# A change to a kernel

A Trainium2 kernel in raw Bass. Each change is traced through the code before it is run; then its result is given, and at the end why.

## The inputs

The reference program's inputs, by name, type and shape:

~~~text
x: float32 [8, 256, 1024]
condB_codebook: float32 [8]
itok_B_2_6: int32 [8]
L0_cond_weight: float32 [1024, 1024]
L0_cond_scale_log: float32 [1024, 8, 1]
L0_cond_lora_A: float32 [64, 1024]
L0_cond_lora_B: float32 [1024, 64]
L1_cond_W_gate: float32 [2752, 1024]
L1_cond_W_up: float32 [2752, 1024]
L1_cond_W_down: float32 [1024, 2752]
L1_cond_A_gate: float32 [1, 16, 16, 1024]
L1_cond_B_gate: float32 [1, 16, 2752, 16]
L1_cond_A_up: float32 [1, 16, 16, 1024]
L1_cond_B_up: float32 [1, 16, 2752, 16]
L1_cond_A_down: float32 [1, 16, 16, 2752]
L1_cond_B_down: float32 [1, 16, 1024, 16]
~~~

## The kernel

This version passes the check below. Parts that the changes do not touch are left out, as marked.

~~~python
import concourse.bass as bass
from concourse import mybir
from contextlib import ExitStack
import numpy as np
def cond_resid_kernel(
    nc: bass.Bass,
    x: bass.AP,
    codebook: bass.AP,
    adapter: bass.AP,
    weight: bass.AP,
    scale_log: bass.AP,
    lora_A: bass.AP,
# ... lines 13 to 23 left out
):
# ... lines 25 to 30 left out
    P = 128
    NB, SEQ, D = x.shape
    TOK = NB * SEQ
    KD = D // P
    CH = 512
    NC = TOK // CH
# ... lines 37 to 39 left out
    NJ = -(-F1 // P)
    FH = F1 - (NJ - 1) * P
    NR = A_gate.shape[1]
    R = A_gate.shape[2]
    BR = NB * R
    CB = CH // SEQ
    CR = CB * R
    RL = lora_A.shape[0]
# ... lines 48 to 50 left out
    HALF = CH
# ... lines 52 to 75 left out
    def sem(name, stack):
        return stack.enter_context(nc.semaphore(name))
    with ctx:
# ... lines 79 to 85 left out
        st = ctx
        XBYTES = 7 * KD // 2 * CH * 4
        CBYTES = 2 * KD * CH * 4
        base = -(-nc.sbuf_base // 32) * 32
# ... lines 90 to 109 left out
        ident = place("ident", [P, P], f32, S0 + 77824)
        lb = place("lb", [P, 2, RL], f32, S0 + 78336)
        minus = place("minus", [P, P], f32r, S0 + 78848)
        lbT = place("lbT", [P, 2, P], f32r, S0 + 79360)
# ... lines 114 to 125 left out
        bank1 = pb("bank1")
        bankA = pb2("bankA")
        bank7 = pb("bank7")
        bank5 = pb("bank5")
        bankC = pb2("bankC")
        bankT = pb("bankT")
        bankD = [bank1[:, :], bank7[:, :]]
        bankW = [bankA[:, 0, :], bankA[:, 1, :]]
# ... lines 134 to 139 stand in the diff
        s_const = sem("s_const", st)
# ... lines 141 to 153 left out
        s_trL = sem("s_trL", st)
        s_lbhi = sem("s_lbhi", st)
        s_lblo = sem("s_lblo", st)
# ... lines 157 to 183 left out
        NIT = NC // 2 * NJ
        NM = 2 * NIT
        M1, M2, M3, M4, M5, M6, M7 = range(7)
        KH = KD // 2
        RING = 5
        def wait(eng, s, n):
            if n > 0:
                eng.wait_ge(s, n)
        def rows_of(j):
            return P if j < NJ - 1 else FH
# ... lines 194 to 204 left out
        ev = place("ev", [P, 2, 4, CH], f32, 2 * XBYTES)
# ... lines 206 to 217 left out
        tm = place("tm", [P, CH], f32, S0 + 60928)
# ... lines 219 to 227 left out
        at = aux("at", [P, KD, P], f32r, 0)
        tx = aux("tx", [2 * CR, CH], f32, 2)
        td_s = aux("td_s", [P, CH], f32, 0)
# ... lines 231 to 242 left out
        NL = 6
# ... lines 244 to 306 left out
        s_pd = sem("p1_pd", st)
        s_t = sem("p1_t", st)
        s_ev = sem("p1_ev", st)
        s_sg = sem("p1_sg", st)
        s_av = sem("p1_av", st)
# ... lines 312 to 314 left out
        s_as = sem("p1_as", st)
        s_a11 = sem("p1_a11", st)
        s_z = sem("p1_z", st)
        s_a22 = sem("p1_a22", st)
        s_a21 = sem("p1_a21", st)
        s_sst = [sem(f"p1_sst{i}", st) for i in range(4)]
# ... lines 321 to 330 left out
        s_tp = sem("p1_tp", st)
# ... lines 332 to 337 stand in the diff
        s_xts = sem("p1_xts", st)
# ... lines 339 to 346 left out
        MK = 5
# ... lines 348 to 353 left out
        with nc.Block() as block:
            @block.sync
            def _(sp):
# ... lines 357 to 376 left out
                def load_an(it):
                    h, j = it // NJ, it % NJ
                    wait(sp, s_ar, it)
                    for half in range(2):
                        for i in range(NI):
                            i_ = min(i, rows_of(j) // Q - 1)
                            sp.dma_start(an[i * Q:(i + 1) * Q, half, :, :],
                                         Ad_d[2 * h * CR:2 * (h + 1) * CR, f_at(half, j) + i_ * Q:f_at(half, j) + (i_ + 1) * Q]
                                         .rearrange("(t c) r -> c t r", t=2)).then_inc(s_an, 16)
                def store_bs(it, g):
                    wait(sp, s_bl, it + 1)
                    wait(sp, s_pd, 7 * (2 * (it - 1) + g + 1))
                    for t in range(2):
                        q = 2 * t + g
                        for blk in range(4):
                            src = bh[:, :].bitcast(f32) if blk < 2 else bt[:, :]
                            sp.dma_start(bs[blk * CR:(blk + 1) * CR, g, t, :].bitcast(f32),
                                         src[q * Q:(q + 1) * Q, :]).then_inc(s_bs[g], 16)
                def load_raw(c, o0, o1, s, signal):
                    sp.dma_start(xr[:, s, 0:o1 - o0, :], XR_d[c, o0:o1, :, :].rearrange("k p n -> p k n")).then_inc(signal, 16)
                def load_x(q):
                    s = XORD[q]
                    sp.wait_ge(s_pd, 7 * (NM // 2 - 1) + q + 1)
# ... lines 400 to 447 left out
                def store_s(it, n):
                    h, j = it // NJ, it % NJ
                    rows = rows_of(j)
                    sp.wait_ge(s_as, 4 * it + n + 1)
                    sp.dma_start(LT_d[(M5, M6, M3, M7)[n], h, j, 0:rows, :],
# ... lines 453 to 459 stand in the diff
                        sp.wait_ge(s_sst[(M5, M6, M3, M7).index(prod)], 16 * n)
                    else:
                        sp.wait_ge({M1: s_a11, M4: s_a22, M2: s_a21}[prod], 16 * n)
# ... lines 463 to 489 left out
                def load_lb(o):
                    rows = lora_B.rearrange("(i o r) c -> i o r c", i=NI, r=Q)[:, bass.ds(o, 1), :, :]
                    for twice in range(2):
                        sp.dma_start(lb[:, twice, :], rows.rearrange("i o r c -> i (o r) c")).then_inc(s_lb, 16)
# ... lines 494 to 513 left out
                sp.wait_ge(s_trL, 1)
                load_lb(1)
                sp.wait_ge(s_dq, 2)
# ... lines 517 to 524 stand in the diff
                    if o == 0:
# ... lines 526 to 580 left out
                for u in range(END):
                    mm, p, it, m = split(u)
                    if u in LFIRST or u in RFIRST:
                        sp.wait_ge(s_pd, u)
# ... lines 585 to 587 left out
                            load_r(0, k)
                    if p == 0:
                        if m == 0 and it > 0:
                            store_bs(it, 1)
                        if m == 1 and it + 1 < NIT:
                            store_bs(it + 1, 0)
                    if p == 3 and 0 <= mm + 2 < NM:
                        load_wn(mm + 2)
                    if 7 * (NM // 2 - 1) <= u < 7 * (NM // 2):
                        load_x(u - 7 * (NM // 2 - 1))
                    if mm == NM // 2 - 1 and p == 4:
                        load_at(1, 0)
                    if mm in (0, NM // 2) and p == 2:
                        load_at(mm // (NM // 2), 1)
                    if m == 0 and 0 <= it - 1 < NIT:
# ... lines 603 to 634 left out
                for n in range(NSTEP):
# ... lines 636 to 642 left out
                    if n == 9:
                        sp.wait_ge(s_bdst, 16 * 2 * KD)
                        for i in range(4):
                            sp.wait_ge(s_sst[i], 16 * NIT)
                        sp.wait_ge(s_a11, 16 * NIT)
                        sp.wait_ge(s_a22, 16 * NIT)
                        sp.wait_ge(s_a21, 16 * NIT)
                        sp.wait_ge(s_al, 4 * NIT)
                        for i in range(4):
                            sp.dma_start(bd[i * CR:(i + 1) * CR, :, :].bitcast(f32),
# ... lines 653 to 658 stand in the diff
                        store(r - 1, k // 2 - 1)
# ... lines 660 to 663 left out
            def _(gp):
                tt = nc.gpsimd.tensor_tensor
                def w_s12(mm):
                    rows = rows_of(mm // 2 % NJ)
                    gp.wait_ge(s_tr, 4 * mm + 3)
                    wait(gp, s_lo, 7 * (mm - 1) + 5)
                    tt(wsrc(S1, rows), wsrc(L21, rows), wsrc(L22, rows), ALU.add).then_inc(s_sum, 1)
                    gp.wait_ge(s_sum, 4 * mm + 1)
                    tt(wsrc(S2, rows), wsrc(S1, rows), wsrc(L11, rows), ALU.subtract).then_inc(s_sum, 1)
# ... lines 673 to 733 left out
                gp.affine_select(out=ident[:, :], in_=ident[:, :], compare_op=ALU.not_equal, fill=1.0,
                                 base=0, pattern=[[-1, P]], channel_multiplier=1).then_inc(s_const, 1)
                gp.wait_ge(s_gp, 2)
                mv = msk[:, :].rearrange("p (b j) -> p b j", b=CB)
                gp.affine_select(out=mv, in_=mv, compare_op=ALU.is_ge, fill=0.0,
                                 base=0, pattern=[[-R, CB], [-CR, 4]], channel_multiplier=1).then_inc(s_gp, 1)
                gp.wait_ge(s_gp, 3)
                gp.affine_select(out=mv, in_=mv, compare_op=ALU.is_ge, fill=0.0,
                                 base=R - 1, pattern=[[R, CB], [CR, 4]], channel_multiplier=-1).then_inc(s_const, 1)
# ... lines 743 to 785 left out
            def _(act):
# ... lines 787 to 793 left out
                def x_hi(h, q):
                    s = XORD[q]
                    if s in (R11, R21, R22):
                        act.wait_ge(s_x[q], 16 * (h + 1))
                        if h == 0 and s != R11:
                            act.wait_ge(s_last, 1 + (s == R22))
                    elif h == 0:
                        act.wait_ge(s_xsum, {T1: 1, T3: 2, T2: 3, T4: 4}[s])
                    else:
                        act.wait_ge(s_x[q], 16 + 16 * (s == T3))
                    for k in range(0, KH, 2):
                        ins = nc.scalar.copy(xh[:, s, k:k + 2, :], xr[:, s, k:k + 2, :])
                        ins.then_inc(s_xhi, 1)
# ... lines 807 to 829 left out
                def silu(it, n):
                    r = slice(0, rows_of(it % NJ))
                    act.wait_ge(s_ev, 4 * 2 * it + (1, 3, 4)[n])
                    q = (slice(0, 1), slice(3, 4), slice(1, 3))[n]
                    nc.scalar.activation(ev[r, 0, q, :], ev[r, 0, q, :], ACT.Silu).then_inc(s_sg, 1)
# ... lines 835 to 843 left out
                def r_hi(pi, k):
                    rows = rows_of(k)
                    act.wait_ge(s_r[k], 16 * (pi + 1))
                    nc.scalar.copy(qh[0:rows, k, :], ql[0:rows, k, :].bitcast(f32)).then_inc(s_rh, 1)
                def l_hi(n):
                    rows = rows_of(n % NJ)
                    act.wait_ge(s_l[n % NL], 16 * (n // NL + 1))
                    nc.scalar.copy(lh[0:rows, n % NL, :], ll[0:rows, n % NL, :].bitcast(f32)).then_inc(s_lh, 1)
                act.wait_ge(s_cb, 16 * (1 + NI))
                nc.scalar.activation(scale[:, :, :], scale[:, :, :], ACT.Exp).then_inc(s_exp, 1)
                def lb_hi(o):
# ... lines 855 to 861 stand in the diff
                def nat_lo(u, end):
# ... lines 863 to 865 left out
                    nc.scalar.copy(lxl[u // KD][:, u % KD, :], bankN[u % 2]).then_inc(s_loX, 1)
                def w_hi(o):
                    for kh in range(2):
                        act.wait_ge(s_trW, 2 * o + kh + 1)
                        nc.scalar.copy(lwh[o % 3][:, kh * TT:(kh + 1) * TT, :], bankW[kh].rearrange("p (k n) -> p k n", k=TT)).then_inc(s_hiW, 1)
# ... lines 871 to 891 left out
                nc.scalar.copy(la[0:RL, :], qsum[0:RL, :]).then_inc(s_lahi, 1)
                act.wait_ge(s_const, 2)
                nc.scalar.activation(minus[:, :], ident[:, :], ACT.Copy, scale=-1.0).then_inc(s_neg1, 1)
# ... lines 895 to 897 left out
                lb_hi(1)
                w_hi(0)
                nat_hi(XFIRST)
# ... lines 901 to 915 stand in the diff
                    out_x1(TURN[o - 1, 3])
# ... lines 917 to 931 left out
                x_hi(0, 3)
                for u in range(END):
                    mm, p, it, m = split(u)
                    r = slice(0, rows_of(it % NJ))
                    live = 0 <= mm < NM
                    if 0 <= u + RING - 1 < 7 * NM:
# ... lines 938 to 945 stand in the diff
                    if m == 0 and p == 5:
                        if it + 1 < NIT:
                            b_hi(it + 1)
                    if live and m == 1 and p == 4:
                        act.wait_ge(s_ar, it + 1)
                        wait(act, s_tdm, 4 * it)
                        wait(act, s_z, 1)
                        for t in range(2):
                            ins = nc.scalar.copy(ad[:, :, t, t, 0, :], ar[:, :, t, :])
                        ins.then_inc(s_adh, 1)
                    if live and p == 0:
                        act.wait_ge(s_pd, u + 1)
                        wait(act, s_ev, 4 * (mm - 1) + 1)
# ... lines 959 to 968 stand in the diff
                        if x_[0] == "l":
                            l_hi(int(x_[1:]))
                        else:
                            r_hi(0, int(x_[1:]))
                nres = 0
                act.wait_ge(s_pd, 7 * NM)
# ... lines 975 to 996 left out
            def _(dve):
# ... lines 998 to 1011 left out
                def lo(v):
# ... lines 1013 to 1015 left out
                    dv.tensor_tensor(rl[:, v % RING, 0:KH * rows], wsrc(RSRC[p], rows),
                                     rh[:, v % RING, 0:KH * rows].bitcast(f32), ALU.subtract).then_inc(s_lo, 1)
                def x_lo(h, q):
                    s = XORD[q]
                    if h == 0:
                        dve.wait_ge(s_xsum, {R11: 1, T3: 2, T2: 4, T1: 3, R21: 4, R22: 3, T4: 4}[s])
                    for k in range(0, KH, 2):
# ... lines 1023 to 1028 stand in the diff
                        wait(dve, s_bs[g], 128 * n)
                    dv.transpose(bt[:, :], bn[:, :, :].rearrange("p a r -> p (a r)")).then_inc(s_bt, 1)
                def b_sub(n):
                    dve.wait_ge(s_bt, 2 * n + 1)
                    b = rows_of(n % NJ)
                    dv.tensor_tensor(bt[2 * CR:4 * CR, 0:b], bt[2 * CR:4 * CR, 0:b], bt[2 * CR:4 * CR, b:2 * b],
                                     ALU.subtract).then_inc(s_bt, 1)
                def b_lo(n):
                    dve.wait_ge(s_bh, n + 1)
                    dv.scalar_tensor_tensor(out=bt[:, :].bitcast(f32r), in0=bt[:, :], scalar=SCALE1,
                                            in1=bh[:, :].bitcast(f32), op0=ALU.mult, op1=ALU.subtract).then_inc(s_bl, 1)
                def x_sum(n):
# ... lines 1041 to 1052 left out
                    elif n > 0:
                        dve.wait_ge(s_xsum, 1)
                    dv.tensor_tensor(r[out_], r[a], r[b], ALU.subtract).then_inc(s_xsum, 1)
                def a_lo(n):
                    it, q = n // 4, n % 4
                    r = slice(0, rows_of(it % NJ))
# ... lines 1059 to 1065 stand in the diff
                        dve.wait_ge(s_atst, 16 * KD)
                        dve.wait_ge(s_bdst, 16 * 2 * KD)
                    if h == 1 and t == 0:
                        for i in range(4):
                            dve.wait_ge(s_dst[i], 16 * 5)
                        for i in range(3):
                            dve.wait_ge(s_raw[i], 16 * 5)
                    if t > 0:
                        dve.wait_ge(s_ts, 2 * h + 1)
                    then(dv.tensor_copy(tx[:, :], b[2 * CR:4 * CR, :]))
                    then(dv.tensor_tensor(tx[:, :], b[0:2 * CR, :], tx[:, :], ALU.add))
                    for i in range(CB):
                        part = tx[:, i * SEQ:(i + 1) * SEQ]
                        ins = dv.tensor_scalar(part, part, half_of[0:2 * CR, i:i + 1], None, ALU.mult)
                    then(ins)
                    block = [slice(i * CR, (i + 1) * CR) for i in range(4)]
                    for i in range(4):
                        ins = dv.tensor_copy(ts[block[i], t, i % 2, :], tx[block[i % 2], :])
                    then(ins)
                    for i in range(4):
                        g = (i + 1) % 2
# ... lines 1087 to 1117 stand in the diff
                def dn_tr(rd, b):
                    r = slice(0, rows_of(rd))
                    dve.wait_ge(s_dn, 16 * (2 * 4 * rd + (b // 2 + 1) * (rows_of(rd) // Q)))
                    wait(dve, s_dst[(0, 1, 3, 2)[b]], 16 * rd)
                    if rd == 5:
                        dve.wait_ge(s_tdst, 32)
                    if rd == 0:
                        dve.wait_ge(s_ts, 2)
# ... lines 1126 to 1179 left out
                settle(dv.tensor_tensor(t(4), t(4), t(5), ALU.min))
# ... lines 1181 to 1187 stand in the diff
                    def after(n):
                        dve.wait_ge(s_dq, base + n)
                    def grouped(a):
                        return a.rearrange("p (g n) -> p g n", g=GR)
                    def per_group(a):
                        return a[:, o, :, None].to_broadcast([P, GR, D // GR])
# ... lines 1194 to 1203 left out
                        return dv.tensor_scalar(buf[i % 3], nrm, thr[:, i:i + 1], step[:, i:i + 1], ALU.is_gt, ALU.mult)
# ... lines 1205 to 1210 stand in the diff
                    for i in range(2, NT):
                        if i + 1 < NT:
                            after(max(7, 2 * i + 1))
# ... lines 1214 to 1219 stand in the diff
                    after(n + 1)
                    chain(dv.tensor_tensor(qb, qa, nrm, ALU.add))
# ... lines 1222 to 1230 left out
                    for i in range(NI):
                        q = slice(i * Q, (i + 1) * Q)
                        dg = eff[q, i * DI + o * Q:i * DI + (o + 1) * Q]
                        ins = dv.tensor_tensor(dg, dg, ident[q, q], ALU.add)
                    chain(ins)
# ... lines 1236 to 1242 stand in the diff
                        dv.tensor_tensor(lwl[o % 3][:, kh * TT:(kh + 1) * TT, :], bankW[kh].rearrange("p (k n) -> p k n", k=TT),
                                         lwh[o % 3][:, kh * TT:(kh + 1) * TT, :].bitcast(f32), ALU.subtract).then_inc(s_loW, 1)
                def adapters_lo(o):
                    dve.wait_ge(s_at, 4 * o + 2)
                    dve.wait_ge(s_bd, 2 * o + 1)
                    for g in range(2):
                        dv.tensor_tensor(at_st[:, :, (2 + g) * CR:(3 + g) * CR],
                                         bankM[:, g * P:(g + 1) * P].rearrange("p (c n) -> p c n", c=NC),
                                         at_st[:, :, g * CR:(g + 1) * CR].bitcast(f32), ALU.subtract).then_inc(s_at, 1)
                    dv.scalar_tensor_tensor(out=bd_lo[:, :], in0=bankM[:, 2 * P:3 * P], scalar=SCALE1, in1=bd_hi[:, :],
                                            op0=ALU.mult, op1=ALU.subtract).then_inc(s_bd, 1)
# ... lines 1254 to 1268 stand in the diff
                b_tr(0)
                b_sub(0)
                lo(1)
                adapters_lo(KD - 1)
# ... lines 1273 to 1280 left out
                for u in range(END):
                    mm, p, it, m = split(u)
                    r = slice(0, rows_of(it % NJ))
                    if 0 <= u + RING - 2 < 7 * NM:
                        lo(u + RING - 2)
                    for n in range(4):
# ... lines 1287 to 1301 stand in the diff
                    if m == 0 and 0 <= it + 1 < NIT:
# ... lines 1303 to 1309 left out
                    if m == 1 and 0 <= it < NIT:
                        if p == 3:
                            dve.wait_ge(s_an, 128 * (it + 1))
                            dve.wait_ge(s_ev, 4 * mm + 1)
# ... lines 1314 to 1321 left out
                    for rd in range(NJ):
# ... lines 1323 to 1327 left out
                        if (mm, p) == (m0, 6):
# ... lines 1329 to 1364 stand in the diff
                            dve.wait_ge(s_ev, 4 * mm + (1, 3, 4)[n])
                            dve.wait_ge(s_sg, 3 * it + n + 1)
                            dv.tensor_tensor(e[:, q, :], e[:, q, :], ev[r, 0, q, :], ALU.mult).then_inc(s_av, 1)
                    for x_ in SPLIT.get(u, ()):
                        if x_[0] == "l":
                            l_lo(int(x_[1:]))
# ... lines 1371 to 1373 left out
                dve.wait_ge(s_pd, 7 * NM)
                for n in range(NSTEP):
# ... lines 1376 to 1381 left out
                        r_lo(0, n + 6)
# ... lines 1383 to 1390 stand in the diff
                        while nres < res_before(r) + RES_RUN[r] * (k + 1) // NJ:
# ... lines 1392 to 1395 left out
            @block.tensor
# ... lines 1397 to 1434 stand in the diff
                def td(n):
                    it, q = n // 4, n % 4
                    h, j = it // NJ, it % NJ
                    rows = rows_of(j)
                    half, t = ((0, 0), (1, 1), (0, 1), (1, 0))[q]
                    pe.wait_ge(s_ad, it + 1)
                    pe.wait_ge(s_ah, n + 1)
# ... lines 1442 to 1448 stand in the diff
                def td_at(u, at_):
                    mm, p, it, m = split(u)
                    for q in range(4):
                        if 7 * m + p == at_[q] and 0 <= it - 1 < NIT:
                            td(4 * (it - 1) + q)
                def lb_group(o):
# ... lines 1455 to 1461 stand in the diff
                        pe.wait_ge(s_lalo, 1)
                    else:
                        pe.wait_ge(s_dq, QS * o)
                    for h in range(2):
                        for part in range(2):
                            last = te.matmul(bankD[h], lbT[:, part, :], la[:, h * HALF:(h + 1) * HALF],
                                             start=part == 0, stop=part == 1)
                    last.then_inc(s_delta, 1)
# ... lines 1470 to 1472 left out
                def nat_group(u):
# ... lines 1474 to 1480 left out
                    for tt in range(TT):
                        last = te.transpose(bankW[u % 2][:, tt * P:(tt + 1) * P], nat_tile(u, tt), ident[:, :])
# ... lines 1483 to 1496 left out
                def w_groups(o):
                    pe.wait_ge(s_dq, QS * (o + 1))
                    for kh in range(2):
# ... lines 1500 to 1503 left out
                        for k in range(TT):
                            last = te.transpose(bankW[kh][:, k * P:(k + 1) * P],
                                                eff[:, (kh * TT + k) * P:(kh * TT + k + 1) * P], ident[:, :])
                        last.then_inc(s_trW, 1)
                def adapters_tr(o):
# ... lines 1509 to 1512 left out
                    for g in range(3):
                        last = te.transpose(bankM[:, g * P:(g + 1) * P], abn[:, g, :], ident[:, :])
                    last.then_inc(s_trM, 1)
                def main(i):
# ... lines 1517 to 1522 stand in the diff
                        if c == 0 and k % TT == 0:
                            pe.wait_ge(s_loW, 2 * o + 1 + k // TT)
                        for n, (a, b) in enumerate(((lwh, lxh), (lwh, lxl), (lwl, lxh))):
                            last = te.matmul(bankY[i % 2], a[o % 3][:, k, :], b[c][:, k, :],
                                             start=(k == 0 and n == 0), stop=(k == KD - 1 and n == 2))
                        if k == KD - 1:
# ... lines 1529 to 1534 stand in the diff
                pe.wait_ge(s_neg1, 1)
# ... lines 1536 to 1539 left out
                lb_group(1)
                w_groups(0)
# ... lines 1542 to 1558 stand in the diff
                main(LAST0)
# ... lines 1560 to 1563 left out
                for u in range(0, 7 * NM):
                    mm, p, it, m = split(u)
                    special = mm in (0, NM // 2)
                    h = it // NJ
# ... lines 1568 to 1602 stand in the diff
                    adds = {M5: ((bd, 2 * h + 1, 1),), M2: ((bd, 2 * h, 0),), M4: ((bd, 2 * h + 1, 0),),
# ... lines 1604 to 1607 left out
                    for t in range(TT):
                        if k == 0:
# ... lines 1610 to 1616 stand in the diff
                        out_ = BANK2[r % 2][t]
                        for i, (a, b) in enumerate(((lh, qh), (lh, ql), (ll, qh))):
                            last = te.matmul(out_, a[0:rows, n % NL, tok], b[0:rows, k, :],
                                             start=(k == 0 and i == 0), stop=(k == NJ - 1 and i == 2 and not adds))
                        if k == NJ - 1:
                            for i, (b, c, half) in enumerate(adds):
                                w = bdn[:, h, :] if b is bdn else bd[:, c, half * CH:(half + 1) * CH]
                                last = te.matmul(out_, td2[:, c, tok], w, start=False, stop=i == len(adds) - 1)
                            last.then_inc(s_run, 1)
                    if k < NJ - 1:
                        last.then_inc(s_mm, 1)
# ... lines 1628 to 1647 left out
~~~

## The check

Each version is built for the chip and then run in the instruction-level simulator with its race detector on. The run must end, and the outputs must be finite and agree with the reference within bounds. A version can fail by a data race, a semaphore race, a deadlock, NaN or inf, wrong values, a read of memory that it has not written, or a refusal by the build. The simulator fills memory that was never written with NaN and refuses most reads of bytes that still belong to an earlier tile. The race detector takes semaphore waits and drains, with what follows from them, as order. Queue order serves between TensorE's matmuls and transposes, except in the row-tile case below; on another engine it does not order a compute instruction's write after an earlier compute instruction's read, whatever the distance. It also counts as data races, when nothing orders them, two engines on one PSUM bank and 32-partition quadrant, reads included; two matmuls from different row tiles of one tiling mode into one bank and quadrant; and two Pool instructions in which different Q7 cores both read or both write the same 16 partitions, the cores being counted from each operand's start partition. A wait on an engine's compute instruction covers its earlier compute instructions. Most reads of SBUF or PSUM bytes last written under another tensor's name are refused, padding included.

## Change 1, to the kernel above

~~~diff
--- before.py
+++ after.py
@@ -134,6 +134,8 @@
         bankY = [bank5[:, :], bankT[:, :]]
         bankM, bankL = bankC[:, 0, :], bankC[:, 1, :]
         bankN = [bankM, bankL]
+        def bankB(o):
+            return bankY[1] if o == 2 else bankL
         assert 2 * RL == P
         s_idx = sem("s_idx", st)
         s_gat0 = sem("s_gat0", st)
@@ -332,6 +334,7 @@
         s_tc = sem("p1_tc", st)
         s_ts = sem("p1_ts", st)
         s_mk = sem("p1_mk", st)
+        s_sl = sem("p1_sl", st)
         s_xtl = sem("p1_xtl", st)
         s_xsum = sem("p1_xsum", st)
         s_xt = sem("p1_xt", st)
@@ -453,7 +456,7 @@
                                  (s1a[:, :], s2a[:, :], s2a[:, :], ev[:, 1, 1, :])[n][0:rows, :]).then_inc(s_sst[n], 16)
                 def store_td(h):
                     for t in range(2):
-                        sp.wait_ge(s_mk, MK * (2 * h + t + 1))
+                        sp.wait_ge(s_mk, 2 * MK * h + (7, 10)[t])
                         sp.dma_start(TD_d[2 * h + t, :, :], td_mk[t][:, :].bitcast(f32)).then_inc(s_tdst, 16)
                 def lt_ready(prod, n):
                     if prod in (M5, M6, M3, M7):
@@ -517,8 +520,9 @@
                 load_weight(1)
                 for n in range(2, 2 * NC):
                     load_nat(n)
-                sp.wait_ge(s_trL, 2)
-                load_lb(2)
+                    if n == 5:
+                        sp.wait_ge(s_trL, 2)
+                        load_lb(2)
                 def block_of(a, o):
                     return a.rearrange("b (i k r) -> b k i r", i=NI, r=Q)[:, bass.ds(o, 1), :, :].rearrange("b k i r -> b (k i) r")
                 def load_adapters(o):
@@ -653,6 +657,7 @@
                                          BdT_d[i // 2].rearrange("(c r) d -> r c d", r=CR)).then_inc(s_bd, 16)
                     if n == 13:
                         store_td(1)
+                    if n == 19:
                         sp.wait_ge(s_tdst, 16 * NC)
                         sp.dma_start(td2[:, :, :].bitcast(f32), TD_d.rearrange("c p n -> p c n")).then_inc(s_td, 16)
                     if r - 1 in FINAL and k in (2, 4, 6, 8):
@@ -855,7 +860,7 @@
                     act.wait_ge(s_trL, o + 1)
                     if o > 0:
                         act.wait_ge(s_delta, o)
-                    nc.scalar.copy(lbT[:, 0, :], bankL[:, 0:P]).then_inc(s_lbhi, 1)
+                    nc.scalar.copy(lbT[:, 0, :], bankB(o)[:, 0:P]).then_inc(s_lbhi, 1)
                 def nat_hi(u):
                     act.wait_ge(s_trX, u + 1)
                     nc.scalar.copy(lxh[u // KD][:, u % KD, :], bankW[u % 2]).then_inc(s_hiX, 1)
@@ -901,15 +906,16 @@
                 for c in range(2):
                     for k in range(KD):
                         nat_lo(XFIRST + KD * c + k, NX)
+                        if c == 0 and k == 2:
+                            lb_hi(2)
                     out_x1(c)
-                lb_hi(2)
                 w_hi(1)
                 adapters_hi(0)
                 for o in range(1, KD - 1):
+                    if o + 2 < KD:
+                        lb_hi(o + 2)
                     out_x1(TURN[o, 0])
                     out_x1(TURN[o, 1])
-                    if o + 2 < KD:
-                        lb_hi(o + 2)
                     out_x1(TURN[o - 1, 2])
                     w_hi(o + 1)
                     adapters_hi(o)
@@ -938,8 +944,8 @@
                         hi(u + RING - 1)
                     if u <= 2:
                         x_hi(0, u + 4)
-                    if 7 * (NM // 2) - 4 <= u < 7 * (NM // 2) + 3:
-                        x_hi(1, u - 7 * (NM // 2) + 4)
+                    if 7 * (NM // 2) - 3 <= u < 7 * (NM // 2) + 4:
+                        x_hi(1, u - 7 * (NM // 2) + 3)
                     if live and m == 1 and p == 4:
                         a_hi(4 * it)
                     act_tail(u, (0, 3, 6))
@@ -959,10 +965,17 @@
                         if m == 0:
                             wait(act, s_ad, it)
                         nc.scalar.copy(tm[r, :], bank1[r, :]).then_inc(s_t, 1)
-                    if live and m == 0 and p in (3, 5):
-                        silu(it, p // 2 - 1)
-                    if live and m == 1 and p == 0:
-                        silu(it, 2)
+                    if it % NJ == 0:
+                        if (m, p) == (0, 6):
+                            silu(it, 0)
+                        if (m, p) == (1, 2):
+                            silu(it, 1)
+                            silu(it, 2)
+                    else:
+                        if live and m == 0 and p in (3, 5):
+                            silu(it, p // 2 - 1)
+                        if live and m == 1 and p == 0:
+                            silu(it, 2)
                     if live and m == 1 and p in (3, 5):
                         store_raw(it, p // 2 - 1)
                     for x_ in SPLIT.get(u, ()):
@@ -1023,6 +1036,39 @@
                         dve.wait_ge(s_xhi, 2 * (7 * h + q) + k // 2 + 1)
                         dv.tensor_tensor(xl[:, s, k:k + 2, :], xr[:, s, k:k + 2, :],
                                          xh[:, s, k:k + 2, :].bitcast(f32), ALU.subtract).then_inc(s_xlo, 1)
+                def take(mm, p):
+                    it, m = mm // 2, mm % 2
+                    r = slice(0, rows_of(it % NJ))
+                    e = ev[r, m, :, :]
+                    if mm in (0, NM // 2):
+                        dve.wait_ge(s_sl, 4 * (it // NJ) + {2: 1, 3: 1, 4: 3, 6: 4}[p])
+                        dve.wait_ge(s_pd, 7 * mm + p + 1)
+                    else:
+                        dve.wait_ge(s_pd, 7 * mm + p + 1)
+                    if p == 2:
+                        dve.wait_ge(s_t, mm + 1)
+                        if m == 1:
+                            wait(dve, s_a11, 16 * it)
+                            wait(dve, s_sst[3], 16 * it)
+                        else:
+                            wait(dve, s_av, 3 * it)
+                        dv.tensor_tensor(e[:, 0:2, :], bankA[r, :, :], tm[r, None, :].to_broadcast([r.stop, 2, CH]),
+                                         ALU.add).then_inc(s_ev, 1)
+                    if p == 3:
+                        if m == 1:
+                            wait(dve, s_a21, 16 * it)
+                            wait(dve, s_as, 4 * it)
+                        dve.wait_ge(s_ev, 4 * mm + 1)
+                        dv.tensor_tensor(e[:, 2, :], bank7[r, :], e[:, 1, :], ALU.add).then_inc(s_ev, 1)
+                    if p == 4:
+                        if m == 1:
+                            wait(dve, s_a22, 16 * it)
+                        dve.wait_ge(s_ev, 4 * mm + 2)
+                        dv.tensor_tensor(e[:, 1:4:2, :], bank5[r, None, :].to_broadcast([r.stop, 2, CH]), e[:, 1:3, :],
+                                         ALU.add).then_inc(s_ev, 1)
+                    if p == 6:
+                        dve.wait_ge(s_ev, 4 * mm + 3)
+                        dv.tensor_tensor(e[:, 1:3, :], bankC[r, :, :], e[:, 1:3, :], ALU.add).then_inc(s_ev, 1)
                 def b_tr(n):
                     dve.wait_ge(s_bn, 64 * (n + 1))
                     for g in range(2):
@@ -1059,7 +1105,7 @@
                     dve.wait_ge(s_ah, n + 1)
                     dv.tensor_tensor(al[r, :], ev[r, 1, (0, 3, 1, 2)[q], :], ah[r, :].bitcast(f32), ALU.subtract).then_inc(s_al, 1)
                 def make_ts(h, t):
-                    b = bankC[:, 1 - t, :]
+                    b = (bankC[:, 1, :], bank1[:, :])[t]
                     dve.wait_ge(s_tp, 2 * h + t + 1)
                     if h == 0 and t == 0:
                         stored(dve, NORD)
@@ -1087,31 +1133,35 @@
                         ins = dv.tensor_tensor(ts[block[i], t, g, :], tx[block[g], :], ts[block[g], t, g, :].bitcast(f32),
                                                ALU.subtract)
                     ins.then_inc(s_ts, 1)
-                def make_td(h, t):
-                    base = MK * (2 * h + t)
+                def take_td(h):
+                    base = 2 * MK * h
+                    rows = [slice(i * CR, (i + 1) * CR) for i in range(4)]
                     dve.wait_ge(s_tdm, 4 * NJ * (h + 1))
                     if h == 0:
                         dve.wait_ge(s_ts, 4)
                     else:
                         for i in range(4):
                             dve.wait_ge(s_dst[i], 16 * NJ)
+                    for t in range(2):
+                        dv.tensor_copy(td_s[rows[2 * t], :], bankT[rows[2 * t + 1], :]).then_inc(s_mk, 1)
+                    for t in range(2):
+                        mine = rows[2 * t]
+                        dve.wait_ge(s_mk, base + t + 1)
+                        dv.tensor_tensor(td_s[mine, :], bankT[mine, :], td_s[mine, :], ALU.add).then_inc(s_mk, 1)
+                def make_td(h, t):
+                    base = 2 * MK * h + 4 + 3 * t
                     rows = [slice(i * CR, (i + 1) * CR) for i in range(4)]
-                    mine, other = rows[2 * t], rows[2 * t + 1]
-                    if t > 0:
-                        dve.wait_ge(s_mk, base)
-                    dv.tensor_copy(td_s[mine, :], bankT[other, :]).then_inc(s_mk, 1)
-                    dve.wait_ge(s_mk, base + 1)
-                    dv.tensor_tensor(td_s[mine, :], bankT[mine, :], td_s[mine, :], ALU.add).then_inc(s_mk, 1)
-                    dve.wait_ge(s_mk, base + 2)
+                    mine = rows[2 * t]
+                    dve.wait_ge(s_mk, base)
                     for b in range(CB):
                         part = td_s[mine, b * SEQ:(b + 1) * SEQ]
                         ins = dv.tensor_scalar(part, part, half_of[mine, b:b + 1], None, ALU.mult)
                     ins.then_inc(s_mk, 1)
-                    dve.wait_ge(s_mk, base + 3)
+                    dve.wait_ge(s_mk, base + 1)
                     for i in (0, 2):
                         ins = dv.tensor_copy(td_mk[t][rows[i], :], td_s[mine, :])
                     ins.then_inc(s_mk, 1)
-                    dve.wait_ge(s_mk, base + 4)
+                    dve.wait_ge(s_mk, base + 2)
                     for i in (1, 3):
                         ins = dv.tensor_tensor(td_mk[t][rows[i], :], td_s[mine, :], td_mk[t][mine, :].bitcast(f32), ALU.subtract)
                     ins.then_inc(s_mk, 1)
@@ -1181,7 +1231,7 @@
                 settle(dv.tensor_tensor(t(6), t(6), t(5), ALU.max))
                 dve.wait_ge(s_exp, 1)
                 settle(dv.reciprocal(rscale[:, :, :].rearrange("p o g -> p (o g)"), scale[:, :, :].rearrange("p o g -> p (o g)")))
-                def quantise(o):
+                def quantise(o, mid, late):
                     base = QS * o
                     def chain(ins):
                         ins.then_inc(s_dq, 1)
@@ -1205,6 +1255,7 @@
                     chain(at_step(0))
                     chain(at_step(1))
                     chain(at_step(2))
+                    mid()
                     after(5)
                     chain(dv.scalar_tensor_tensor(out=qsum[:, :], in0=qa, scalar=cbt[:, 0:1], in1=qb,
                                                   op0=ALU.add, op1=ALU.add))
@@ -1214,6 +1265,7 @@
                             chain(at_step(i + 1))
                         after(2 * i + 3)
                         chain(dv.tensor_tensor(qsum[:, :], qsum[:, :], buf[i % 3], ALU.add))
+                    late()
                     n = QS - 6
                     after(n)
                     chain(dv.tensor_tensor(qa, qsum[:, :], nrm, ALU.subtract))
@@ -1236,7 +1288,7 @@
                     after(n + 6)
                 def lb_lo(o):
                     dve.wait_ge(s_lbhi, o + 1)
-                    dv.tensor_tensor(lbT[:, 1, :], bankL[:, 0:P], lbT[:, 0, :].bitcast(f32), ALU.subtract).then_inc(s_lblo, 1)
+                    dv.tensor_tensor(lbT[:, 1, :], bankB(o)[:, 0:P], lbT[:, 0, :].bitcast(f32), ALU.subtract).then_inc(s_lblo, 1)
                 def w_lo(o):
                     for kh in range(2):
                         dve.wait_ge(s_hiW, 2 * o + kh + 1)
@@ -1254,15 +1306,21 @@
                 dve.wait_ge(s_lahi, 1)
                 dv.tensor_tensor(la[RL:P, :], qsum[0:RL, :], la[0:RL, :].bitcast(f32), ALU.subtract).then_inc(s_lalo, 1)
                 lb_lo(0)
-                quantise(0)
+                quantise(0, lambda: None, lambda: None)
                 lb_lo(1)
-                w_lo(0)
+                def mid_of(o):
+                    w_lo(o - 1)
+                    if o == 1:
+                        lb_lo(2)
+                    else:
+                        adapters_lo(o - 2)
+                def late_of(o):
+                    if 1 < o < KD - 1:
+                        lb_lo(o + 1)
                 for o in range(1, KD):
-                    quantise(o)
-                    if o + 1 < KD:
-                        lb_lo(o + 1)
-                    w_lo(o)
-                    adapters_lo(o - 1)
+                    quantise(o, lambda: mid_of(o), lambda: late_of(o))
+                w_lo(KD - 1)
+                adapters_lo(KD - 2)
                 for n in range(4):
                     w_tr(0, n)
                 lo(0)
@@ -1287,15 +1345,12 @@
                         v = u + 7 - n
                         if v % 7 == 0 and 0 <= v // 7 < NM:
                             w_tr(v // 7, n)
+                    if mm in (0, NM // 2) and p == 3:
+                        make_ts(mm // (NM // 2), 0)
                     if u <= 3:
                         x_lo(0, u + 3)
-                    if 7 * (NM // 2) - 3 <= u < 7 * (NM // 2) + 4:
-                        x_lo(1, u - 7 * (NM // 2) + 3)
-                    if mm in (0, NM // 2):
-                        if p == 2:
-                            make_ts(mm // (NM // 2), 0)
-                        if p == 4:
-                            make_ts(mm // (NM // 2), 1)
+                    if 7 * (NM // 2) - 2 <= u < 7 * (NM // 2) + 5:
+                        x_lo(1, u - 7 * (NM // 2) + 2)
                     if m == 1 and p == 5 and 0 <= it < NIT:
                         a_lo(4 * it)
                     dve_tail(u, (1, 4, 7))
@@ -1329,36 +1384,23 @@
                             dn_tr(rd, B21)
                         if (mm, p) == (m0 + 1, 0):
                             dn_tr(rd, B22)
-                    if mm == NM // 2 + 1 and p in (3, 4):
-                        make_td(0, p - 3)
+                    if mm == NM // 2 + 1 and p == 3:
+                        take_td(0)
+                    if mm == NM // 2 + 1 and p in (4, 5):
+                        make_td(0, p - 4)
                     if 0 <= mm < NM:
                         e = ev[r, m, :, :]
-                        if p in (2, 3, 4, 6):
-                            dve.wait_ge(s_pd, u + 1)
-                        if p == 2:
-                            dve.wait_ge(s_t, mm + 1)
-                            if m == 1:
-                                wait(dve, s_a11, 16 * it)
-                                wait(dve, s_sst[3], 16 * it)
-                            else:
-                                wait(dve, s_av, 3 * it)
-                            dv.tensor_tensor(e[:, 0:2, :], bankA[r, :, :], tm[r, None, :].to_broadcast([r.stop, 2, CH]),
-                                             ALU.add).then_inc(s_ev, 1)
-                        if p == 3:
-                            if m == 1:
-                                wait(dve, s_a21, 16 * it)
-                                wait(dve, s_as, 4 * it)
-                            dve.wait_ge(s_ev, 4 * mm + 1)
-                            dv.tensor_tensor(e[:, 2, :], bank7[r, :], e[:, 1, :], ALU.add).then_inc(s_ev, 1)
-                        if p == 4:
-                            if m == 1:
-                                wait(dve, s_a22, 16 * it)
-                            dve.wait_ge(s_ev, 4 * mm + 2)
-                            dv.tensor_tensor(e[:, 1:4:2, :], bank5[r, None, :].to_broadcast([r.stop, 2, CH]), e[:, 1:3, :],
-                                             ALU.add).then_inc(s_ev, 1)
-                        if p == 6:
-                            dve.wait_ge(s_ev, 4 * mm + 3)
-                            dv.tensor_tensor(e[:, 1:3, :], bankC[r, :, :], e[:, 1:3, :], ALU.add).then_inc(s_ev, 1)
+                        if mm in (0, NM // 2):
+                            if p == 5:
+                                take(mm, 2)
+                                take(mm, 3)
+                            if p == 6:
+                                make_ts(mm // (NM // 2), 1)
+                        elif p in (2, 3, 4, 6):
+                            if mm in (1, NM // 2 + 1) and p == 2:
+                                take(mm - 1, 4)
+                                take(mm - 1, 6)
+                            take(mm, p)
                         if m == 1 and p in (2, 4, 6):
                             n = p // 2 - 1
                             q = (slice(0, 1), slice(3, 4), slice(1, 3))[n]
@@ -1383,8 +1425,10 @@
                     r_, k_ = (n - 2) // NJ, (n - 2) % NJ
                     if r_ % 2 == 1 and 0 < r_ // 2 + 1 < NRUN // 2:
                         r_lo(r_ // 2 + 1, k_)
-                    if n in (7, 8):
-                        make_td(1, n - 7)
+                    if n == 8:
+                        take_td(1)
+                    if n in (9, 10):
+                        make_td(1, n - 9)
                     if r > 0 and k in (0, 2, 4, 6):
                         evict(r - 1, k // 2)
                     if r < len(RES_RUN):
@@ -1397,38 +1441,39 @@
             def _(pe):
                 te = nc.tensor
                 OPND = (R11, T2, R21, T3, T1, T4, R22)
-                def product(u, ks, first, signal):
+                def product(u, signal):
                     mm, p, it, m = split(u)
                     rows = rows_of(it % NJ)
-                    last = None
-                    for k in ks:
+                    for k in range(KH):
                         cols = slice(k * rows, (k + 1) * rows)
                         for n, (a, b) in enumerate(((rh, xh), (rh, xl), (rl, xh))):
                             last = te.matmul(OUT[p][0:rows, :], a[:, u % RING, cols], b[:, OPND[p], k, :],
-                                             start=first and k == ks[0] and n == 0,
+                                             start=k == 0 and n == 0,
                                              stop=k == KH - 1 and n == 2 and p in (0, 1, 3))
                     if signal:
                         last.then_inc(s_pd, 1)
-                def lora(u):
+                def lora(u, signal):
                     mm, p, it, m = split(u)
                     h, rows = it // NJ, rows_of(it % NJ)
                     half, t = {2: (0, 0), 4: (1, 1), 5: (1, 0), 6: (0, 1)}[p]
                     pe.wait_ge(s_ts, 2 * h + t + 1)
                     pe.wait_ge(s_bs[m], 128 * (it + 1))
                     te.matmul(OUT[p][0:rows, :], bs[:, m, t, half * rows:(half + 1) * rows], ts[:, t, m, :],
-                              start=False, stop=True).then_inc(s_pd, 1)
+                              start=False, stop=True).then_inc(signal, 1)
                 def T(h, t):
                     if h == 0 and t == 0:
                         pe.wait_ge(s_bd, 2 * KD)
                     pe.wait_ge(s_atl, 16 * (2 * h + t + 1))
                     pe.wait_ge(s_xlo, 2 * (7 * h + (3 if t == 0 else 7)))
-                    if h == 1:
+                    if t == 1:
+                        pe.wait_ge(s_t, h * NM // 2 + 1)
+                    elif h == 1:
                         pe.wait_ge(s_ev, 4 * (NM // 2))
                     ops = ((R11, 0), (R21, KH)) if t == 0 else ((R11, 0), (T1, 0), (R22, KH))
                     for n, (s, k0) in enumerate(ops):
                         for k in range(KH):
                             for i, x_ in enumerate((xh, xl)):
-                                last = te.matmul(bankC[:, 1 - t, :], at[:, k0 + k, :], x_[:, s, k, :],
+                                last = te.matmul((bankC[:, 1, :], bank1[:, :])[t], at[:, k0 + k, :], x_[:, s, k, :],
                                                  start=(n == 0 and k == 0 and i == 0),
                                                  stop=(n == len(ops) - 1 and k == KH - 1 and i == 1))
                     last.then_inc(s_tp, 1)
@@ -1442,7 +1487,7 @@
                     pe.wait_ge(s_al, n + 1)
                     begin, end = j == 0 and q == 0, j == NJ - 1 and q == 3
                     if begin:
-                        wait(pe, s_mk, 2 * MK * h)
+                        wait(pe, s_mk, 4 * h)
                     lhs = ad[0:rows, half, t, :, :, :].rearrange("p s h n -> p (s h n)")
                     te.matmul(bankT[:, :], lhs, ah[0:rows, :], start=begin, stop=False)
                     te.matmul(bankT[:, :], lhs, al[0:rows, :], start=False, stop=end).then_inc(s_tdm, 1)
@@ -1455,7 +1500,7 @@
                     pe.wait_ge(s_lb, 32 * (o + 1))
                     if o > 0:
                         pe.wait_ge(s_lblo, o)
-                    te.transpose(bankL[:, 0:P], lb[:, :, :].rearrange("p t r -> p (t r)"), ident[:, :]).then_inc(s_trL, 1)
+                    te.transpose(bankB(o)[:, 0:P], lb[:, :, :].rearrange("p t r -> p (t r)"), ident[:, :]).then_inc(s_trL, 1)
                 def lora_delta(o):
                     pe.wait_ge(s_lblo, o + 1)
                     if o == 0:
@@ -1517,6 +1562,8 @@
                     o, c = ORDER[i]
                     if i >= 2:
                         pe.wait_ge(s_x1t, i - 1)
+                    if i == 1:
+                        pe.wait_ge(s_lblo, 3)
                     if o == 0:
                         pe.wait_ge(s_loX, KD * (c + 1))
                     for k in range(KD):
@@ -1529,6 +1576,10 @@
                             last.then_inc(s_main, 1)
                         if o == 0 and c < 2:
                             nat_step(XFIRST + KD * c + k, NX)
+                            if (c, k) == (0, 2):
+                                lb_group(2)
+                            if (c, k) == (1, 5):
+                                lora_delta(2)
                 pe.wait_ge(s_const, 2)
                 lb_group(0)
                 lora_delta(0)
@@ -1542,17 +1593,17 @@
                 lora_delta(1)
                 nat_group(XFIRST)
                 for o in range(KD - 1):
+                    if 0 < o < KD - 2:
+                        lb_group(o + 2)
                     main(TURN[o, 0])
                     main(TURN[o, 1])
                     if o == 0:
                         pe.wait_ge(s_loX, NX)
-                    if o + 2 < KD:
-                        lb_group(o + 2)
-                    if o > 0:
+                    else:
                         main(TURN[o - 1, 2])
+                        if o + 2 < KD:
+                            lora_delta(o + 2)
                     w_groups(o + 1)
-                    if o + 2 < KD:
-                        lora_delta(o + 2)
                     adapters_tr(o)
                     if o > 0:
                         main(TURN[o - 1, 3])
@@ -1568,35 +1619,36 @@
                     td_at(u, (0, 3, 6, 9))
                     if special and p == 2:
                         T(h, 0)
-                    if special and p == 4:
+                    if special and p == 6:
                         T(h, 1)
                     pe.wait_ge(s_lo, u + 1)
                     if special:
                         pe.wait_ge(s_xlo, 2 * (7 * h + p + 1))
+                        if p == 5:
+                            pe.wait_ge(s_tc, 8 * h + 2)
+                    if mm in (1, NM // 2 + 1) and p == 0:
+                        pe.wait_ge(s_tc, 8 * h + 6)
                     if p == 0:
                         wait(pe, s_t, mm)
                     else:
                         wait(pe, s_ev, 4 * (mm - 1) + (0, 1, 1, 2, 3, 4, 4)[p])
-                    if special and p in (5, 6):
-                        pe.wait_ge(s_ts, 2 * h + p - 4)
                     if u == 4:
                         pe.wait_ge(s_x1t, NORD)
-                    start = True
-                    if special and p in (3, 5):
-                        product(u, range(0, KH - 1), start, False)
-                        lora(u - 1)
-                        product(u, range(KH - 1, KH), False, p == 3)
+                    product(u, special or p in (0, 1, 3))
+                    if special:
                         if p == 5:
-                            lora(u)
-                    else:
-                        product(u, range(KH), start, p in (0, 1, 3))
-                        if p in (2, 4, 5, 6) and not (special and p in (2, 4)):
-                            lora(u)
+                            lora(u - 3, s_sl)
+                            lora(u, s_sl)
+                    elif p in (2, 4, 5, 6):
+                        lora(u, s_pd)
+                    if mm in (1, NM // 2 + 1) and p == 1:
+                        lora(u - 4, s_sl)
+                        lora(u - 2, s_sl)
                 for n in range(NSTEP):
                     r, k = n // NJ, n % NJ
                     prod, h, rows = PORD[r // 2], r % 2, rows_of(k)
-                    if n < 7:
-                        td_at(7 * NM + n, (0, 2, 4, 6))
+                    if n < 8:
+                        td_at(7 * NM + n, (1, 3, 5, 7))
                     pe.wait_ge(s_ll, n + 1)
                     if h == 0:
                         pe.wait_ge(s_rl, NJ * (r // 2) + k + 1)
@@ -1610,7 +1662,7 @@
                             if r == 0:
                                 pe.wait_ge((s_t, s_ev, s_ev, s_ev)[t], (NM, 4 * (NM - 1) + 1, 4 * (NM - 1) + 1, 4 * (NM - 1) + 2)[t])
                             elif r == 1:
-                                pe.wait_ge((s_ev, s_ev, s_ev, s_mk)[t], (4 * (NM - 1) + 3, 4 * NM, 4 * NM, 4 * MK)[t])
+                                pe.wait_ge((s_ev, s_ev, s_ev, s_mk)[t], (4 * (NM - 1) + 3, 4 * NM, 4 * NM, 2 * MK + 4)[t])
                             else:
                                 pe.wait_ge(s_ev2, TT * (r - 2) + t + 1)
                         tok = slice(t * P, (t + 1) * P)
~~~

### Trace

**Step 1, the hunks in order.**
- `bankB(o)`: bankT (`bankY[1]`) for o=2, else bankL. New semaphore `s_sl`.
- `store_td` waits 7 and 10. `load_lb(2)` moves inside the nat loads. The td2 load moves from n=13 to n=19.
- ACT: `lb_hi(2)` and later ones move earlier, `x_hi(1,·)` shifts by one u, and silu is re-timed when `it % NJ == 0`.
- DVE: `take` is factored out, `make_ts(h,1)` reads bank1, `make_td` is split into `take_td` (4 incs) and `make_td` (3 each), `quantise` gets mid/late hooks, and `x_lo(1,·)` shifts.
- PE: in special mm every product signals `s_pd`, and the LoRA matmuls come later and signal `s_sl`. T(h,1) goes to bank1 at p=6. td waits `4*h`. `lb_group`/`lora_delta` move. Tail td moves to steps 1, 3, 5, 7.

**Step 2, bankT for lb(2).** PE writes it after main(0)'s k=2, once `s_lblo` is at least 2. ACT `lb_hi(2)` waits for trL 3 and delta 2. DVE `lb_lo(2)` is in the middle of `quantise(1)`, behind `w_lo(0)`, which main(0) needs. Main(1), the next writer of bankT, has `pe.wait_ge(s_lblo, 3)`. `lora_delta(2)` waits for dq 2·QS, and nothing in `quantise(1)` needs main(1). There is no cycle here.

**Step 3, lb(3) onward.** `lb_group(3)` uses bankL after `pe.wait_ge(s_loX, NX)`. DVE `lb_lo(3)` is late in `quantise(2)`. `lora_delta(3)` waits for lblo 4 and dq 3·QS. The last trip is o=KD-3, giving index KD-1 on PE and ACT; DVE reaches it through `late_of(KD-2)`. The counts match. `w_lo` covers 0..KD-2 in mid hooks and KD-1 after; `adapters_lo` covers 0..KD-3, then KD-2, then KD-1.

**Step 4, mk counts.** For h=0, `take_td` gives 4, `make_td` t=0 ends at 7 and t=1 at 10, matching `(7, 10)[t]`. For h=1 the end of `take_td` is 14 = `2 * MK + 4`, the value that guards the bank in BANK2. td for h=1 begins after mk 4, when both halves of bankT have been read.

**Step 5, PSUM in special mm=0.** T(0,0) writes `bankC[:,1]` before p=2. `make_ts(0,0)` reads it in its first two operations. If `then` increments `s_tc` (its body is left out), p=5's wait for 2 covers both reads. T(0,1) writes bank1 after `s_t` 1, when ACT has copied it to tm. Product u=7 writes bank1 after `s_tc` 6, the two reads of `make_ts(0,1)`. OUT's printed lines do not show its mapping, but either half of bankC is free at p=5 or p=6.

**Step 6, progress through mm=0 and 1.** DVE at u=3 does `make_ts(0,0)`, then `x_lo(0,6)`, which T(0,1) needs at xlo 14. At u=5 `take(0,2)` waits for sl 1, from the LoRA after product 5. At u=6 comes `make_ts(0,1)`. At u=8 PE issues LoRA for u=4 and u=6 (sl 3, 4). DVE at u=9 does `take(0,4)`, `take(0,6)`, `take(1,2)`. Product 11 waits for ev 3, which is `take(0,4)`. This advances. Could `dn_tr(0,·)`, which waits for ts 2, now precede `make_ts(0,1)` on DVE? That depends on m0, in a left-out line.

**Step 7, silu without `live`.** If the u loop reached 7·NM+6, `silu(NIT,0)` would wait for s_ev 8·NIT+1, beyond the total of 8·NIT. END is left out. Nothing printed decides this.

**Step 8, who overwrites bs?** The LoRA matmul reads `bs[:, m, t, ...]`. The rewriter is SP:
`wait(sp, s_bl, it + 1)`, `wait(sp, s_pd, 7 * (2 * (it - 1) + g + 1))`, then DMAs into `bs[blk * CR:(blk + 1) * CR, g, t, :]`.
At SP u=7 (m=1, p=0, it=0) the call is `store_bs(1, 0)`. It waits for s_bl 2 and s_pd 7, and then writes g=0 for both t.

Before the change, s_pd 7 meant that the LoRA of mm=0, p=6 was complete, and with it all earlier bs[0] readers. Now the special branch signals by `product(u, special or p in (0, 1, 3))`. s_pd reaches 7 on the product for u=6. LoRA for u=4 and u=6 is issued at the end of u=8: `lora(u - 4, s_sl)`, `lora(u - 2, s_sl)`. Both read `bs[:, 0, t, ...]`, with t=1 for each. They come after the product that signals s_pd 9.

**Step 9, does another wait close it?** `s_bl` 2 comes from DVE `b_lo(1)`. ACT's `b_hi(it + 1)` is at m=0, p=5, and DVE's block for it+1 has `m == 0`, so its printed condition puts it at u ≤ 6. DVE first waits for sl 3 at u=9. So s_bl 2 does not follow the late LoRA. The top wait in SP's loop is at most s_pd u = 7 at this point. LoRA waits for `s_bs[m]` at least 128, which was met by the first store and does not hold back the second. No printed SP wait names s_sl. The DMA write to bs[.,0,1] and the PE reads are unordered. The same happens at mm=NM/2, where `store_bs(NJ+1, 0)` waits for s_pd 7·(NM/2+1) while two reads of bs[.,0,1] are still to come.

**Step 10, the remaining places.** `load_x` waits per product, and LoRA does not read x. For ts in h=1, `make_ts(1,0)` waits for tp 3, after all LoRA of h=0. `take(·,2)` for m=0 waits for av 3·it, so silu's late in-place operation on ev is covered. td2 at n=19 depends on left-out SP and PE waits.

**Step 11, weighing.** The bs overwrite follows from printed lines on every schedule: s_pd no longer covers the deferred LoRA reads. The doubts about END, m0 and the td2 timing rest on unseen lines. The detector goes by order rather than by timing, so the forecast is a data race between SP's bs DMA and the PE matmul reading bs, early in the first expert block.

Verdict before the run: it fails with a data race (chance of passing: 10 in 100).

### Result

The version failed with a data race.

~~~text
RaceCondition: Single-core race (core 0)
READ(bs_100) without proper synchronization with prior op WRITE(bs_100) that updates p1_bs0 to 208, but this READ only waited on p1_bs0 >= 128. The prior op is SDMA packets on HWDGE queue of SP (qSPDynamicHW) engines 0,1,2,3,4,5,6,7,8,9,10,11,12,13,14,15 (#196 on engine 0).
Prior Instruction I-421 :  SP DMACopy out=[dt.float32@bs_100_set+256:[[1024, 32], [1, 256]]] in=[dt.float32@bh_99_set+16384:[[256, 32], [1, 256]]] queue=qSPDynamicHW mode=Copy oob_is_err=True cce_op=AluOpType.bypass single_packet=False ant_dge_precooked=False  update:S[p1_bs0]+=16
Current Instruction I-12335 :  PE Matmult wait:S[p1_bs0]>=128 out=[dt.float32@bank5_set:[[512, 128], [1, 512]]] in=[dt.float32r@ts_107_set+1024:[[2048, 128], [1, 512]], dt.float32r@bs_100_set+384:[[1024, 128], [1, 128]]] start_tensor_calc=False stop_tensor_calc=True tile_size=(128, 128) tile_position=(0, 0)  update:S[p1_sl]++1
~~~

## Trying a fix

Steps 8 and 9 found this fault: `p1_bs0` is `s_bs[0]`, 208 is 128 + 80 from `store_bs(1, 0)`, and the `bank5` matmul signalling `p1_sl` is LoRA p=4. `store_bs` must also wait for `s_sl` 4, then 8 at `it = NJ + 1`.

~~~diff
--- before.py
+++ after.py
@@ -390,4 +390,6 @@
                     wait(sp, s_bl, it + 1)
                     wait(sp, s_pd, 7 * (2 * (it - 1) + g + 1))
+                    if g == 0 and it > 0 and (it - 1) % NJ == 0:
+                        sp.wait_ge(s_sl, 4 * ((it - 1) // NJ + 1))
                     for t in range(2):
                         q = 2 * t + g
~~~

The waits for 4 and 8 cover all LoRA readers of `bs[:, 0, ...]` in the two special blocks. The g=1 readers still signal `s_pd`. SP now stands at u=7 until PE ends u=8, but the printed PE waits up to there need DVE only through u=6 and loads issued earlier, so a cycle is unlikely. Left-out lines, `END` in the silu code and the `td2` load could still hide a second fault. Chance of passing: 77 in 100.

The patched version passed the check.

The run confirms that the wait on `s_sl` removes the race and that SP's longer stand at u=7 closes no cycle; the patched version was not run on a chip. It cures the fault and keeps the deferral. It orders slightly more than the fault needs: the four t=0 DMAs wait too, though their readers, p=2 and p=5, precede the product that brings `s_pd` to 7. By the printed lines the wait could stand inside the loop before t=1, which was not run. The wait for 8 was not tested alone.

## Why change 1 failed

The message and the check's text give the rule: a read by PE and a later DMA write of the same bytes need an order between them that rests on semaphore waits. Before the change `lora` itself incremented s_pd, so the store's wait covered these reads. A chip can be harmed: the Trainium skill's page "Trainium Architecture — The Big Picture" says that engines synchronize only through semaphores and that unsynchronized access to the same memory is a real hazard. New bs data can land before the read.

The trace in hindsight. The forecast of a data race was right, and steps 8 and 9 decided it. Steps 5, 6, 7 and 10 left doubts on unprinted lines (OUT, m0, END, the td2 guards). The patch touches only the bs store and the patched version passed, so under this check none of those doubts is a fault in it. The second occurrence, at mm=NM/2, is covered there by the wait for s_sl 8 at it = NJ + 1.

To carry over. When a consumer is postponed and its increment moved to a new semaphore, list every wait on the old semaphore that released the consumer's operands, DMA refills included, and check that each still covers the late read.
